# A change to a kernel

A Trainium2 kernel in raw Bass for eight cores. Each change is traced through the code before it is run; then its result is given, and at the end why.

## The inputs

From the reference program:

~~~python
kernel_name = 'mk_xattn_ffn_d2_seqx_r8_9bd6ae'
~~~

The reference program's inputs, by name, type and shape, before any split over the cores:

~~~text
x: float32 [16, 256, 128]
ctx_1024: float32 [16, 1601, 128]
mask_BxSxS2_ik1: int32 [16, 256, 1601]
mask_BxS_ik0: int32 [16, 256]
L0_xattn_Wq: float32 [16, 128, 8]
L0_xattn_bq: float32 [16, 8]
L0_xattn_Wk: float32 [16, 128, 8]
L0_xattn_bk: float32 [16, 8]
L0_xattn_Wv: float32 [16, 128, 8]
L0_xattn_bv: float32 [16, 8]
L0_xattn_Wo: float32 [128, 128]
L0_xattn_bo: float32 [128]
L0_ffn_gate_w: float32 [128, 4]
L0_ffn_gate_b: float32 [4]
L0_ffn_dp_w1: float32 [128, 64]
L0_ffn_dp_b1: float32 [64]
L0_ffn_dp_w2: float32 [64, 1]
L0_ffn_dp_b2: float32 [1]
L0_ffn_ew1: float32 [4, 128, 256]
L0_ffn_eb1: float32 [4, 256]
L0_ffn_ew2: float32 [4, 256, 128]
L0_ffn_eb2: float32 [4, 128]
L1_xattn_Wq: float32 [128, 1024]
L1_xattn_Wkv: float32 [128, 2048]
L1_xattn_Wout: float32 [1024, 128]
L1_xattn_bout: float32 [128]
L1_ffn_Wr: float32 [128, 16]
L1_ffn_Wg: float32 [16, 128, 64]
L1_ffn_Wu: float32 [16, 128, 64]
L1_ffn_Wd: float32 [16, 64, 128]
L1_ffn_Sg: float32 [128, 128]
L1_ffn_Su: float32 [128, 128]
L1_ffn_Sd: float32 [128, 128]
~~~

## The kernel

This version passes the check below. Parts that the changes do not touch are left out, as marked.

~~~python
from contextlib import ExitStack
import numpy as np
import concourse.bass as bass
from concourse import mybir
F32 = mybir.dt.float32
F16 = mybir.dt.float16
BF16 = mybir.dt.bfloat16
I32 = mybir.dt.int32
ALU = mybir.AluOpType
ACT = mybir.ActivationFunctionType
AX = mybir.AxisListType
P = 128
BANK = 512
CORES = 8
MASK_FILL = -1e30
# ... lines 16 to 28 left out
class Jobs:
# ... lines 30 to 36 left out
    def filled(self, job):
        return self.place[job] + 1
# ... lines 39 to 54 left out
def keep_warm(nc, bank, rows, columns, n):
    for _ in range(n):
        nc.tensor.matmul(bank, rows, columns, start=True, stop=True)
class Layernorm:
    def __init__(self, nc, ctx, sh, tag, split, turned=None, xn=None, x16=None):
        self.nc, self.sh, self.split, self.x16, self.whole = nc, sh, split, x16, x16 is None
        TT = sh.TT
# ... lines 62 to 72 left out
        self.s_xn = ctx.enter_context(nc.semaphore(f"{tag}_xn_tiles"))
# ... lines 74 to 78 left out
        nc, sh = self.nc, self.sh
# ... lines 80 to 90 left out
        nc, sh = self.nc, self.sh
# ... lines 92 to 112 left out
def cross_attention_0(nc, sh, a, B, SQ):
    ctx_in, mask_in = a["ctx_1024"], a["mask_BxSxS2_ik1"]
    Wq, bq, Wk, bk, Wv, bv, Wo, bo = (a["L0_xattn_" + n] for n in ("Wq", "bq", "Wk", "bk", "Wv", "bv", "Wo", "bo"))
    SK = ctx_in.shape[1]
    H, D, DK = Wq.shape
    G, HG, CP = 4, 4, 4
    KT = tiles(SK)
    NT = len(KT)
    CH = tiles(SK, BANK)
    NC = len(CH)
    U = G * NT
    UNITS = B * U
    QT = SQ // P
    TT = sh.TT
    assert HG * CP * DK == P and H == G * HG and H * DK == P and QT == 2 and B == 2
    INNER = a["L1_xattn_Wq"].shape[1]
    TB = BANK // P
    SLOTS, SCORES, LAG, PV_LAG, AHEAD = 5, 5, 2, 4, 2
    W = HG * DK
    K0_DIRECT = (0, 1)
    K0_PLACED = tuple((c,) for c in range(len(K0_DIRECT), NC))
    lead_in = [("ctxT", 0, 0), ("kd", 0, 0), ("q", 0, 0), ("mask", 0, 0), ("ctxT", 0, 1)]
# ... lines 135 to 137 left out
    for u, job in ((0, ("kd", 0, 1)), (1, ("mask", 0, 1)), (2, ("v", 0, 0)), (2, ("ctxT", 0, 2)), (3, ("k", 0, 2)),
                   (4, ("v", 0, 1)), (5, ("ctxT", 0, 3)), (5, ("k", 0, 0)), (6, ("mask", 0, 2)), (7, ("k", 0, 3)),
                   (8, ("k", 0, 1)), (9, ("v", 0, 2)), (9, ("q", 0, 1)), (10, ("mask", 0, 3)), (11, ("v", 0, 3))):
# ... lines 141 to 149 left out
    for c in range(NC):
        place(("mask", 1, c), 0, 3 * NT + 4 * c + 7) if c < 2 else place(("mask", 1, c), 1, 4 * c - 5)
        place(("v", 1, c), 0, 3 * NT + 4 * c + 8) if c < 1 else place(("v", 1, c), 1, 4 * c - 4)
    place(("y", 0), 1, PV_LAG + 2)
    order = lead_in + [j for u in range(UNITS) for j in at[u]] + [("y", B - 1)]
    jobs = Jobs([(j, "act" if j[:2] == ("ctxT", 0) and j[2] else "dve") for j in order], 2)
    q_jobs = [j for j in order if j[0] == "q"]
    def early(j):
# ... lines 158 to 165 stand in the diff
            return ctx.enter_context(nc.sbuf_tensor("a0_" + name, shape, dt))
        def ps(name, shape, dt=F32):
            return ctx.enter_context(nc.psum_tensor("a0_" + name, shape, dt))
        def sem(name):
            return ctx.enter_context(nc.semaphore("a0_" + name))
        w_in = sb("w_in", [D, 3, H, DK])
        wq_rows = sb("wq_rows", [D, G, CP, W])
# ... lines 173 to 183 stand in the diff
        ctx_rows = sb("ctx_rows", [P, NT, D])
        ctxT = [sb(f"ctxT{b}", [D, SK]) for b in range(B)]
        mask_i = sb("mask_i", [P, QT, SK], I32)
        fill = sb("fill", [P, QT, SK], BF16)
        fillT = sb("fillT", [P, NT, SQ], BF16)
        k_parts = [sb(f"k_parts{i}", [P, SK], F16) for i in range(2)]
        q_mix = sb("q_mix", [P, SQ], F16)
        k_op = [[sb(f"k_op{b}_{g}", [P, SK], F16) for g in range(G)] for b in range(B)]
        q_op = [[sb(f"q_op{b}_{g}", [P, HG, SQ], F16) for g in range(G)] for b in range(B)]
# ... lines 193 to 196 left out
        e = [sb(f"e{i}", [P, HG, SQ]) for i in range(SLOTS)]
        vn = [sb(f"vn{i}", [P, HG, 32]) for i in range(SLOTS)]
        attn = sb("attn", [P, G, SQ])
        yb = sb("yb", [P, QT, P])
        wq1_in = sb("wq1_in", [D, INNER])
        wkv1_in = sb("wkv1_in", [D, 2 * INNER])
        mask1_i = sb("mask1_i", [P, TT], I32)
        w_e1_in = sb("w_e1_in", list(sh.w_e1[0].shape))
        E0 = sh.b2_rows.shape[1]
# ... lines 206 to 226 stand in the diff
        s_ctx = sem("ctx_rest_in")
        s_mask_head = sem("mask_first_chunk_in")
        s_mask = sem("mask_rest_in")
# ... lines 230 to 236 stand in the diff
        s_fill = sem("fill_chunks")
        s_filled = sem("bank_filled")
        s_emptied = {"dve": sem("bank_emptied_dve"), "act": sem("bank_emptied_act")}
        s_hi = {"act": sem("hi_part_ready_act"), "dve": sem("hi_part_ready_dve")}
        s_k0 = [sem(f"k_placed_group0_{n}") for n in range(len(K0_PLACED))]
        s_k = [sem(f"k_placed_group{g}") for g in range(G)]
# ... lines 243 to 254 left out
        def wait_emptied(eng, job):
            who, count = jobs.emptied(job)
            eng.wait_ge(s_emptied[who], count)
        def wait_hi(eng, job):
            who = "act" if job in hi_by["act"] else "dve"
            eng.wait_ge(s_hi[who], hi_by[who].index(job) + 1)
# ... lines 261 to 279 left out
        def _(sp):
# ... lines 281 to 288 left out
            def load_mask(b, part, s):
                m = mask_in[b].rearrange("(t p) s -> p t s", p=P)
                sp.dma_start(mask_i[:, :, part], m[:, :, part]).then_inc(s, 16)
            def place_k(b, g, s0, r, s, copies=range(CP)):
# ... lines 293 to 313 stand in the diff
                wait_hi(sp, last)
                place_k(0, 0, s0, r, s_k0[n], (0, 2))
                wait_emptied(sp, last)
                place_k(0, 0, s0, r, s_k0[n], (1, 3))
                if n == len(K0_PLACED) - 2:
                    sp.wait_ge(s_filled, jobs.filled(("ctxT", 0, NC - 1)))
# ... lines 320 to 326 left out
            sp.wait_ge(s_fill, NC)
            load_mask(1, slice(0, BANK), s_mask_head)
            load_mask(1, slice(BANK, SK), s_mask)
            with nc.allow_non_contiguous_dma(reason="narrow weights, once"):
                for dst, src in late:
                    sp.dma_start(dst, src).then_inc(s_late, 16)
            wait_emptied(sp, ("k", 1, NC - 1))
            for g in range(1, G):
                sp.wait_ge(s_k[g], 16 * CP)
# ... lines 336 to 344 left out
        def _(pool):
            nc.gpsimd.memset(sh.ident[:, :], 0.0).then_inc(s_id, 1)
            pool.wait_ge(s_id, 1)
            nc.gpsimd.affine_select(out=sh.ident[:, :], in_=sh.ident[:, :], compare_op=ALU.not_equal, fill=1.0,
# ... lines 349 to 362 stand in the diff
            def place_q(job):
                _, b, g = job
                wait_emptied(pool, job)
                for i in range(HG):
                    nc.gpsimd.tensor_scalar(q_op[b][g][:, i, :], q_mix[:, :], head_rows[:, i:i + 1], 1.0,
                                            ALU.mult, ALU.mult).then_inc(s_qop, 1)
            def scaled_v(n):
# ... lines 370 to 378 left out
                nc.gpsimd.tensor_tensor(vn[slot][0:r, :, 0:DK],
                                        v[0:r, t, g * w:(g + 1) * w].rearrange("p (h k) -> p h k", h=HG),
                                        recip[slot][0:r, :].unsqueeze(2).to_broadcast([r, HG, DK]),
                                        ALU.mult).then_inc(s_vn, 1)
            def widen_wo():
                pool.wait_ge(s_wo, 32)
                pool.wait_ge(s_wide, 1)
                for g in range(G):
                    nc.gpsimd.tensor_scalar(wo_wide[:, g, :, 0:DK],
                                            wo_in[:, g * HG * DK:(g + 1) * HG * DK].rearrange("p (h k) -> p h k", h=HG),
                                            1.0, 1.0, ALU.mult, ALU.mult).then_inc(s_wide, 1)
            done = Steps()
            def rounded(dst, src):
                nc.gpsimd.tensor_scalar(dst, src, 1.0, 1.0, ALU.mult, ALU.mult).then_inc(s_prep, 1)
# ... lines 393 to 419 left out
            def scaled(src):
                def write():
                    nc.gpsimd.tensor_scalar(src, src, W_SCALE, 1.0, ALU.mult, ALU.mult).then_inc(s_prep, 1)
# ... lines 423 to 435 left out
            for b in range(B):
                for c in range(NC):
# ... lines 438 to 440 left out
            for pair, src, scale in ((sh.wk1, wkv1_in[:, 0:INNER], True), (sh.wv1, wkv1_in[:, INNER:], False),
                                     (sh.wq1, wq1_in[:, :], True)):
                if scale:
                    preparations.append(scaled(src))
# ... lines 445 to 459 stand in the diff
                if n == NT:
                    widen_wo()
                if n == U:
                    pool.wait_ge(s_late, 16 * len(late))
                    wait_emptied(pool, ("ctxT", B - 1, NC - 1))
# ... lines 465 to 467 left out
        def _(pe):
            def project(b, groups):
                out = bank[jobs.bank(("y", b))]
                for g in groups:
                    pe.wait_ge(s_att, b * G + g + 1)
# ... lines 473 to 477 left out
            def job(j, groups_done=0):
# ... lines 479 to 482 left out
                if j[0] == "ctxT":
                    _, b, c = j
                    pe.wait_ge(*((s_ctx, 16 * CTX_DMAS * (b + 1)) if c else (s_ctx_head, 16 * (b + 1))))
                    for t in range(4 * c, min(4 * c + 4, NT)):
                        r = KT[t][1]
                        mm = nc.tensor.transpose(bk_[:, (t % 4) * P:(t % 4) * P + r], ctx_rows[0:r, t, :],
                                                 sh.ident[0:r, 0:r])
                elif j[0] == "mask":
                    _, b, c = j
                    turned = bk_[:, :].bitcast(BF16)
                    pe.wait_ge(s_fill, b * NC + c + 1)
                    for t in range(4 * c, min(4 * c + 4, NT)):
                        s0, r = KT[t]
                        for q in range(QT):
                            at_ = (t % 4) * SQ + q * P
# ... lines 498 to 504 stand in the diff
                elif j[0] == "kd":
# ... lines 506 to 526 stand in the diff
                                              w_in[:, 2, :, :].rearrange("p h k -> p (h k)"), start=True, stop=True)
                elif j[0] == "wo":
                    pe.wait_ge(s_wide, 1 + G)
                    for g in range(G):
                        mm = nc.tensor.transpose(bk_[:, g * P:(g + 1) * P],
                                                 wo_wide[:, g, :, :].rearrange("p h k -> p (h k)"), sh.ident[:, :])
# ... lines 533 to 536 left out
                mm.then_inc(s_filled, 1)
            def scores(n):
# ... lines 539 to 541 left out
                if t == 0:
                    pe.wait_ge(s_qop, HG * (q_jobs.index(("q", b, g)) + 1))
# ... lines 544 to 546 left out
                elif b == g == 0 and t in [4 * chunks[0] for chunks in K0_PLACED]:
                    pe.wait_ge(s_k0[[4 * chunks[0] for chunks in K0_PLACED].index(t)], 16 * CP)
                elif t == 0:
                    pe.wait_ge(s_k[g], 16 * CP * (b + 1 if g else 1))
                if g == 0 and t % 4 == 0:
                    wait_emptied(pe, ("mask", b, t // 4))
# ... lines 553 to 562 left out
            def pv(n):
# ... lines 564 to 567 left out
                if t == 0 and n:
                    pe.wait_ge(s_att, b * G + g)
                for i in range(HG):
                    mm = nc.tensor.matmul(attn_acc[32 * i:32 * i + 32, g % 2, :], vn[n % SLOTS][0:r, i, :],
                                          e[n % SLOTS][0:r, i, :], start=(t == 0), stop=(t == NT - 1))
# ... lines 573 to 584 stand in the diff
                if n >= AHEAD:
                    scores(n)
                for j in at[n]:
                    job(j)
                if n >= PV_LAG:
                    pv(n - PV_LAG)
            for n in range(UNITS - PV_LAG, UNITS):
                pv(n)
                if n == UNITS - PV_LAG:
                    who, count = jobs.free(("y", B - 1))
                    pe.wait_ge(s_emptied[who], count)
                    wait_emptied(pe, ("wo",))
                    project(B - 1, range(G - 1))
            keep_warm(nc, score[0][:, 0, 0:P], sh.ident_bf[:, :], sh.ident_bf[:, :], 10)
# ... lines 599 to 605 stand in the diff
            if j[0] == "q" and q_jobs.index(j):
                eng.wait_ge(s_qop, HG * q_jobs.index(j))
            if j[0] == "k" and j[1]:
                for s in s_k0 + s_k[1:]:
                    eng.wait_ge(s, 16 * CP)
        @block.scalar
# ... lines 612 to 638 stand in the diff
                                         bias=bias).then_inc(s_hi["act"], 1)
                elif jobs.emptied(j)[0] == "act":
                    s0, r = CH[j[2]]
# ... lines 642 to 649 stand in the diff
                r = KT[n % U % NT][1]
                if n >= SLOTS:
                    act.wait_ge(s_pv, n - SLOTS + 1)
                for i in range(HG):
# ... lines 654 to 656 left out
                    ex = nc.scalar.activation(e[n % SLOTS][0:r, i, :], score[w % SCORES][0:r, i % 2, :], ACT.Exp,
                                              bias=neg_max[n % SLOTS][0:r, i:i + 1],
# ... lines 659 to 662 left out
        @block.vector
        def _(dve):
            dve.wait_ge(s_x, 16)
            for t in range(TT):
# ... lines 667 to 679 stand in the diff
                bk_ = bank[jobs.bank(j)]
                dve.wait_ge(s_filled, jobs.filled(j))
                if j[0] == "ctxT":
                    s0, r = CH[j[2]]
                    ins = nc.vector.tensor_copy(ctxT[j[1]][:, s0:s0 + r], bk_[:, 0:r])
                elif j[0] == "mask":
# ... lines 686 to 689 left out
                    if b:
                        dve.wait_ge(s_score, 2 * ((b - 1) * U + NT * (G - 1) + hi_))
                    ins = nc.vector.tensor_copy(fillT[0:r, lo:hi_, :],
                                                turned[0:r, 0:(hi_ - lo) * SQ].rearrange("p (t q) -> p t q", q=SQ))
                elif j[0] == "v":
# ... lines 695 to 700 stand in the diff
                                                  bv_all[0:r, :].unsqueeze(1).to_broadcast([r, hi_ - lo, P]), ALU.add)
                elif j[0] == "kd":
                    s0, r = CH[j[2]]
                    dve.wait_ge(s_kd_hi, j[2] + 1)
                    for c in (1, 3):
                        rows = slice(c * W, (c + 1) * W)
                        x = k_op[0][0][rows, s0:s0 + r]
                        ins = nc.vector.scalar_tensor_tensor(out=x, in0=bk_[rows, 0:r], scalar=bk_rep[rows, :], in1=x,
# ... lines 709 to 711 left out
                elif j[0] in "qk":
                    bias, N = bias_of(j)
                    hi = high_part(j)
                    if j in hi_by["dve"]:
                        target_free(dve, j)
                        nc.vector.tensor_scalar(hi, bk_[:, 0:N], bias, None, ALU.add).then_inc(s_hi["dve"], 1)
# ... lines 718 to 755 left out
            def copy_attn(bg):
                b, g = divmod(bg, G)
                dve.wait_ge(s_pv, (bg + 1) * NT)
                if b:
                    dve.wait_ge(s_filled, jobs.filled(("y", b - 1)))
                nc.vector.tensor_copy(attn[:, g, :], attn_acc[:, g % 2, :]).then_inc(s_att, 1)
            dve.wait_ge(s_id, 2)
# ... lines 763 to 772 stand in the diff
                maximum(n)
            for n in range(UNITS):
                if n >= NT and n % NT == PV_LAG:
# ... lines 776 to 783 stand in the diff
                    reciprocal(n - LAG)
            for n in range(UNITS - LAG, UNITS):
                reciprocal(n)
            copy_attn(B * G - 1)
            empty(("y", B - 1))
            dve.wait_ge(s_y, B * (1 + QT))
def moe_ffn_0(nc, sh):
    TT, DH = sh.TT, sh.DH
    D, E, HE = sh.w_e1[0].shape
    HC = HE // P
    N = E * HC
    CH = tiles(sh.ctx16[0][0].shape[1], BANK)
    NC = len(CH)
    assert HC == 2 and TT * P == BANK and TT * (DH + E) <= BANK
    HBANKS, HIDS, YBANKS, VBANKS = 3, 4, 2, 2
    with ExitStack() as ctx:
        def sb(name, shape, dt=F32):
            return ctx.enter_context(nc.sbuf_tensor("f0_" + name, shape, dt))
        def ps(name):
            return ctx.enter_context(nc.psum_tensor("f0_" + name, [P, BANK], F32))
        def sem(name):
            return ctx.enter_context(nc.semaphore("f0_" + name))
# ... lines 806 to 822 left out
        ln = Layernorm(nc, ctx, sh, "ln1", split=True, turned=hbank[HBANKS - 1][:, :])
# ... lines 824 to 842 left out
        def _(pe):
            def project(m):
# ... lines 845 to 909 left out
        def _(act):
            def copy_early(m):
                kind, n = early[m]
                act.wait_ge(s_vfilled, m + 1)
                if kind == "k":
                    s0, r = CH[n]
                    nc.scalar.activation(sh.k[0][0][:, s0:s0 + r], vbank[m % VBANKS][:, 0:r], ACT.Copy,
                                         scale=1.0 / W_SCALE).then_inc(s_khi, 1)
                else:
                    nc.scalar.activation(sh.v[:, n, 0:BANK], vbank[m % VBANKS][:, :], ACT.Copy).then_inc(s_v, 1)
            def rectify(n):
# ... lines 921 to 923 left out
                nc.scalar.activation(hid[n % HIDS][:, :], hbank[n % HBANKS][:, :], ACT.Relu,
                                     bias=sh.b_e1[:, n:n + 1]).then_inc(s_hid, 1)
# ... lines 926 to 1038 left out
def cross_attention_1(nc, sh, a, B, SQ):
    D, INNER = sh.wq1[0].shape
    TT = sh.TT
    DH = sh.DIM_HEAD
    HP = INNER // P
    SK = sh.ctx16[0][0].shape[1]
    KT = tiles(SK)
    NT = len(KT)
    CH = tiles(SK, BANK)
    NC = len(CH)
    QT = SQ // P
    U = HP * QT
    UNITS = B * U
    PAIRS1 = B * HP
    SLOTS, BANKS, QPAIRS = 4, 4, 4
# ... lines 1054 to 1061 left out
    for n, (b, half) in enumerate(((0, 1), (1, 0), (1, 1))):
        for t in range(NT):
            extra[2 + PER * n + PER * t // NT].append(("v", b, half, t))
    for n in range(1, PAIRS1):
        b, p = divmod(n, HP)
        extra[max(0, QT * n - 3)].append(("q", b, p))
        for c in range(NC):
            extra[0 if n == 1 else QT * n - 3 + c // 2].append(("k", b, p, c))
    extra[U + 1].append(("y", 0))
    def step(s):
        first, second = ([("t", s - 1, i, c) for c in range(NC)] if 1 <= s <= UNITS else [] for i in range(2))
        pv = [("pv", s - 2)] if s >= 2 else []
        half = [[("scores", s, k)] if s < UNITS else [] for k in range(2)]
# ... lines 1075 to 1082 stand in the diff
    def emptier(j):
        if j[0] == "t":
            return "dve" if j[2:] in ((0, 3), (1, 0), (1, 2)) else "act"
        return "act" if j[0] in ("k", "pv") else "dve"
    jobs = Jobs([(j, emptier(j)) for j in order], BANKS)
    q_jobs, k_jobs = ([j for j in order if j[0] == kind] for kind in "qk")
    with ExitStack() as ctx:
        def sb(name, shape, dt=F32):
            return ctx.enter_context(nc.sbuf_tensor("a1_" + name, shape, dt))
        def ps(name, shape, dt=F32):
            return ctx.enter_context(nc.psum_tensor("a1_" + name, shape, dt))
        def sem(name):
            return ctx.enter_context(nc.semaphore("a1_" + name))
# ... lines 1096 to 1110 left out
        score = ps("score", [P, NC * BANK])
        bank = [ps(f"bank{i}", [P, BANK]) for i in range(BANKS)]
        x16 = [sh.xnT[:, :].bitcast(F16)[:, i * B * SQ:(i + 1) * B * SQ] for i in range(2)]
        ln = Layernorm(nc, ctx, sh, "ln2", split=True, x16=x16, turned=score[:, 0:BANK],
                       xn=outT[:, 0:TT * P // SQ, :].rearrange("p h q -> p (h q)").rearrange("p (t d) -> p t d", t=TT))
        s_filled = sem("bank_filled")
# ... lines 1117 to 1145 left out
        def _(sp):
            with nc.allow_non_contiguous_dma(reason="narrow weights, once"):
# ... lines 1148 to 1150 left out
                for m, (i, k, n) in enumerate(gu_pieces):
                    if m >= 2:
                        sp.wait_ge(s_split, m - 1)
                    src = a["L1_ffn_" + ("Sg", "Su")[i]]
                    if k < PAIRS:
                        src = a["L1_ffn_" + ("Wg", "Wu")[i]][2 * k:2 * (k + n)].rearrange("e d f -> d e f")
# ... lines 1157 to 1161 left out
        def _(pe):
            def project(b, pairs, out):
# ... lines 1164 to 1170 left out
            def job(j):
                if jobs.free(j):
                    who, count = jobs.free(j)
                    pe.wait_ge(s_emptied[who], count)
                bk_ = bank[jobs.bank(j)]
                if j[0] == "q":
                    _, b, p = j
                    for n, (x, y) in enumerate(PASSES):
                        mm = nc.tensor.matmul(bk_[:, 0:SQ], sh.wq1[x][:, p * P:(p + 1) * P],
                                              x16[y][:, b * SQ:(b + 1) * SQ], start=(n == 0), stop=(n == 2))
                elif j[0] == "k":
                    _, b, p, c = j
                    s0, r = CH[c]
                    for n, (x, y) in enumerate(PASSES):
                        mm = nc.tensor.matmul(bk_[:, 0:r], sh.wk1[x][:, p * P:(p + 1) * P],
                                              sh.ctx16[b][y][:, s0:s0 + r], start=(n == 0), stop=(n == 2))
                elif j[0] == "v":
                    _, b, half, t = j
                    s0, r = KT[t]
                    w = slice(half * BANK, (half + 1) * BANK)
                    for i, (x, y) in enumerate(PASSES):
                        mm = nc.tensor.matmul(bk_[0:r, :], sh.ctx16[b][x][:, s0:s0 + r], sh.wv1[y][:, w],
                                              start=(i == 0), stop=(i == 2))
                elif j[0] == "t":
                    _, d, i, c = j
                    pe.wait_ge(s_norm, 2 * d + i + 1)
                    for t in range(4 * c, min(4 * c + 4, NT)):
                        s0, r = KT[t]
                        mm = nc.tensor.transpose(bk_[0:r, (t % 4) * P:(t % 4 + 1) * P],
                                                 e[(2 * d + i) % SLOTS][:, s0:s0 + r], sh.ident[:, :])
                elif j[0] == "pv":
                    _, d = j
                    b, p, q = unit(d)
                    wait_emptied(pe, ("t", d, 1, NC - 2))
                    wait_emptied(pe, ("t", d, 1, NC - 1))
                    wait_emptied(pe, ("v", b, p // (HP // 2), NT - 1))
                    for t in range(NT):
                        r = KT[t][1]
                        for i in range(2):
                            h = 2 * p + i
                            mm = nc.tensor.matmul(bk_[DH * i:DH * (i + 1), 0:P], v[0:r, t, h * DH:(h + 1) * DH],
                                                  eT[d % 2][i][0:r, t, :], start=(t == 0), stop=(t == NT - 1),
                                                  skip_group_check=True)
                elif j[0] == "y":
                    mm = project(j[1], range(HP), bk_)
                mm.then_inc(s_filled, 1)
            def scores(d, half):
# ... lines 1218 to 1225 left out
                for s0, r in CH[2 * half:2 * half + 2]:
                    for m, (x, y) in enumerate(PASSES):
                        for i in range(2):
                            rows = slice(DH * i, DH * (i + 1))
# ... lines 1230 to 1259 left out
        def _(act):
            ln.scalar(act)
            ln.scalar_out(act)
            def q_high(j):
# ... lines 1264 to 1268 left out
                nc.scalar.activation(qT[0][:, n % QPAIRS, :], bank[jobs.bank(j)][:, 0:SQ], ACT.Copy,
                                     scale=-1.0 / W_SCALE).then_inc(s_qhi, 1)
            def copy_k(j):
# ... lines 1272 to 1275 left out
                nc.scalar.activation(k_in[m % 2][:, 0:r], bank[jobs.bank(j)][:, 0:r], ACT.Copy,
                                     scale=1.0 / W_SCALE).then_inc(s_emptied["act"], 1)
            def copy_turned(j):
# ... lines 1279 to 1281 left out
                dst, src = turned(j)
# ... lines 1283 to 1314 left out
        def _(pool):
            done = Steps()
            def split_k(j):
# ... lines 1318 to 1323 left out
                src = k_in[m % 2][:, 0:r]
# ... lines 1325 to 1328 left out
            def split_gu(m):
                def write():
                    i, k, n = gu_pieces[m]
                    src = w_gu_in[m % 2][:, 0:n, :]
# ... lines 1333 to 1368 left out
        def _(dve):
            def empty(j):
                dve.wait_ge(s_filled, jobs.filled(j))
                bk_ = bank[jobs.bank(j)]
                if j[0] == "y":
                    add_to_resid(j[1], bk_)
                elif j[0] == "q":
                    n = j[1] * HP + j[2]
                    dve.wait_ge(s_qhi, n + 1)
                    hi, lo = (x[:, n % QPAIRS, :] for x in qT)
                    nc.vector.scalar_tensor_tensor(out=lo, in0=bk_[:, 0:SQ], scalar=-1.0 / W_SCALE, in1=hi,
                                                   op0=ALU.mult, op1=ALU.subtract).then_inc(s_emptied["dve"], 1)
                elif j[0] == "v":
                    _, b, half, t = j
                    if b:
                        dve.wait_ge(s_filled, jobs.filled(("pv", U // 2 * (half + 1) - 1)))
                    r = KT[t][1]
                    nc.vector.tensor_copy(v[0:r, t, half * BANK:(half + 1) * BANK], bk_[0:r, :]).then_inc(s_emptied["dve"], 1)
                else:
                    if j[1] >= 2:
                        dve.wait_ge(s_filled, jobs.filled(("pv", j[1] - 2)))
                    dst, src = turned(j)
                    nc.vector.tensor_copy(dst, src).then_inc(s_emptied["dve"], 1)
# ... lines 1392 to 1441 left out
def moe_ffn_1(nc, sh, out):
    TT, E, F = sh.TT, sh.order.shape[1], sh.F
    D = sh.w_gu[0].shape[0]
# ... lines 1445 to 1450 left out
    with ExitStack() as ctx:
        def sb(name, shape, dt=F32):
            return ctx.enter_context(nc.sbuf_tensor("f1_" + name, shape, dt))
        def ps(name):
            return ctx.enter_context(nc.psum_tensor("f1_" + name, [P, BANK], F32))
        def sem(name):
            return ctx.enter_context(nc.semaphore("f1_" + name))
# ... lines 1458 to 1474 left out
        ln = Layernorm(nc, ctx, sh, "ln3", split=True)
# ... lines 1476 to 1492 left out
        block = ctx.enter_context(nc.Block())
        HALF = TT // 2
        def slot(n):
# ... lines 1496 to 1501 stand in the diff
            for n in range(N - LAST):
                pool.wait_ge(s_hi, n + 1)
                hi, lo = hid[n % HIDS]
# ... lines 1505 to 1514 left out
        def _(pe):
            def gate_up(n):
# ... lines 1517 to 1519 left out
                for k, dst in enumerate((gbank[n % RING], ubank[n % RING])):
                    for i, (w, x) in enumerate(PASSES):
                        if n + k == 0 and i < 2:
                            pe.wait_ge(*((ln.s_hi, 1) if i == 0 else (ln.s_lo, 1)))
# ... lines 1524 to 1526 left out
            def router():
                pe.wait_ge(ln.s_out, 1)
# ... lines 1529 to 1602 left out
        def _(dve):
# ... lines 1604 to 1630 left out
            for k in range(TOP):
                src = left if k else prob
# ... lines 1633 to 1677 left out
def program(nc, a, out):
    B, SQ, D = a["x"].shape
    SK = a["ctx_1024"].shape[1]
    TT = B * SQ // P
# ... lines 1682 to 1686 left out
        def sb(name, shape, dt=F32):
            return ctx.enter_context(nc.sbuf_tensor(name, shape, dt))
        sh = Shared()
        sh.TT, sh.DH, sh.F, sh.PAIRS, sh.DIM_HEAD = TT, DH, F, E1 * F // P, 64
        sh.resid = sb("resid", [P, TT, D])
        sh.xnT = sb("xnT", [D, B * SQ])
        sh.stats = sb("stats", [P, TT, 6])
        sh.ident = sb("ident", [P, P])
        sh.unused, sh.tables_brought = sb("unused", [P, 16]), 0
        sh.ident_bf = sb("ident_bf", [P, P], BF16)
        sh.ctx_space = [[sb(f"ctx16_{b}_{i}", [D, SK + SK % 2], F16) for i in range(2)] for b in range(B)]
        sh.ctx16 = [[x[:, 0:SK] for x in pair] for pair in sh.ctx_space]
        sh.wq1, sh.wk1, sh.wv1 = ([sb(f"{x}_{i}", [D, INNER], F16) for i in range(2)] for x in ("wq1", "wk1", "wv1"))
        sh.w_out1 = sb("w_out1", [P, INNER // P, D])
        sh.b_out1 = sb("b_out1", [P, D])
        sh.mask_fill = sb("mask_fill", [P, TT])
# ... lines 1703 to 1723 left out
        sh.w_gu = [sb(f"w_gu{i}", [D, 2, sh.PAIRS + 1, P], F16) for i in range(2)]
        sh.w_d = sb("w_d", [P, sh.PAIRS + 1, D])
        sh.w_router1 = sb("w_router1", [D, E1])
        sh.select = sb("select", [P, TT, E1, F], F16)
        sh.order = sb("order", [P, E1])
        sh.ident16 = sb("ident16", [P, P], F16)
# ... lines 1730 to 1749 left out
~~~

## The check

Each version is built for the chip and then run in the instruction-level simulator with its race detector on. The run must end, and the outputs must be finite and agree with the reference within bounds. A version can fail by a data race, a semaphore race, a deadlock, NaN or inf, wrong values, a read of memory that it has not written, or a refusal by the build. The simulator fills memory that was never written with NaN and refuses most reads of bytes that still belong to an earlier tile.

## Change 1, to the kernel above

~~~diff
--- before.py
+++ after.py
@@ -158,8 +158,8 @@
         return j in lead_in or j[:2] == ("k", 0)
     hi_by = {"act": [j for j in order if j[0] in "qk" and early(j)],
              "dve": [j for j in order if j[0] in "qk" and not early(j)]}
-    fill_at = {0: (0, 1), 3: (0, 2), 6: (0, 3)}
-    fill_at |= {NT + 17 + 2 * c: (1, c) for c in range(NC)}
+    fill_at = {1: (0, 2), 4: (0, 3)}
+    fill_at |= {NT + 15 + 2 * c: (1, c) for c in range(NC)}
     CTX_DMAS = 2 if SK % P else 1
     with ExitStack() as ctx:
         def sb(name, shape, dt=F32):
@@ -173,11 +173,13 @@
         wo_in = sb("wo_in", [P, P])
         wo_wide = sb("wo_wide", [P, G, HG, 32])
         wo_T = sb("wo_T", [P, G, P])
-        bk_col = sb("bk_col", [P, 1])
-        bk_rep = sb("bk_rep", [P, 1])
-        bq_raw = sb("bq_raw", [P, G])
+        bq_in = sb("bq_in", [G, W])
+        bk_in = sb("bk_in", [1, P])
+        bq_rows = sb("bq_rows", [G, CP, W])
+        bk_rows = sb("bk_rows", [1, CP, W])
+        bias_cols = sb("bias_cols", [P, G + 2])
+        bq_cols, bk_rep, bk_col = bias_cols[:, 0:G], bias_cols[:, G:G + 1], bias_cols[:, G + 1:G + 2]
         wk_rows = sb("wk_rows", [D, CP, W])
-        bq_cols = sb("bq_cols", [P, G])
         head_rows = sb("head_rows", [P, HG])
         bv_all = sb("bv_all", [P, P])
         bo_all = sb("bo_all", [P, P])
@@ -206,21 +208,24 @@
         b2_in = sb("b2_in", [1, E0, D])
         b2_low = [sb(f"b2_low{i}", [1, E0, D], BF16) for i in range(2)]
         score = [ps(f"score{i}", [P, HG // 2, SQ]) for i in range(SCORES)]
+        w_stage = [x[0:H, :, :].rearrange("h a b -> h (a b)") for x in e[2:5]]
+        w_turned = [x[:, :, :].rearrange("p h q -> p (h q)")[:, 0:P] for x in score[0:3]]
+        bias_turned = score[3][:, :, :].rearrange("p h q -> p (h q)")[:, 0:G + 2]
         attn_acc = ps("attn_acc", [P, 2, SQ])
         bank = [ps(f"bank{i}", [P, BANK]) for i in range(2)]
         ln = Layernorm(nc, ctx, sh, "ln0", split=False, turned=score[SCORES - 1][:, :, :].rearrange("p h q -> p (h q)"))
         s_x = sem("x_in")
-        s_wk = sem("k_weights_in")
-        s_wq = sem("q_weights_in")
-        s_wk_head = sem("k_weights_group0_in")
-        s_wq_head = sem("q_weights_group0_in")
-        s_b = sem("k_biases_in")
-        s_bk_rep = sem("k_biases_group0_in")
-        s_bq_in = sem("q_biases_in")
-        s_wk_rows = sem("wk_rows_written")
+        s_w_in = [sem(f"weights_in_{i}") for i in range(3)]
+        s_w_turned = [sem(f"weights_turned_{i}") for i in range(3)]
+        s_w = [sem(f"weights_placed_{i}") for i in range(3)]
+        s_b = sem("qk_biases_in")
+        s_bv = sem("v_biases_in")
+        s_b_turned = sem("qk_biases_turned")
+        s_b_cols = sem("qk_biases_placed")
+        s_wk_first = sem("wk_rows_written")
+        s_wq_first = sem("wq_rows_group0_written")
         s_kd = sem("k_direct_first_lo_ready")
         s_kd_hi = sem("k_direct_hi_ready")
-        s_wv = sem("v_weights_in")
         s_wo = sem("output_weights_in")
         s_late = sem("later_weights_in")
         s_ctx_head = sem("ctx_first_chunk_in")
@@ -230,7 +235,7 @@
         s_stats = sem("x_stats_done")
         s_const = sem("const_steps")
         s_wq_rows = sem("wq_rows_written")
-        s_bq = sem("bq_cols_written")
+        s_b_rows = sem("bias_rows_written")
         s_zero = sem("vn_zeroed")
         s_wide = sem("wo_wide_steps")
         s_id = sem("ident_steps")
@@ -293,21 +298,19 @@
                 for c in copies:
                     sp.dma_start(k_op[b][g][W * c:W * c + W, s0:s0 + r],
                                  k_parts[c % 2][W * g:W * g + W, s0:s0 + r]).then_inc(s, 16)
+            def load_w(i, w):
+                sp.dma_start(w_stage[i], w.rearrange("h d k -> h (d k)")).then_inc(s_w_in[i], 16)
             sp.dma_start(sh.resid[:, :, :], a["x"].rearrange("b (q p) d -> p (b q) d", p=P)).then_inc(s_x, 16)
+            load_w(1, Wk)
+            load_w(0, Wq)
             load_ctx(0)
-            with nc.allow_non_contiguous_dma(reason="narrow weights, once"):
-                sp.dma_start(w_in[:, 1, 0:HG, :], Wk[0:HG].rearrange("h d k -> d h k")).then_inc(s_wk_head, 16)
-                sp.dma_start(w_in[:, 0, 0:HG, :], Wq[0:HG].rearrange("h d k -> d h k")).then_inc(s_wq_head, 16)
+            sp.dma_start(bq_in[:, :], bq.rearrange("(g h) k -> g (h k)", g=G)).then_inc(s_b, 16)
+            sp.dma_start(bk_in[:, :], bk.rearrange("(o h) k -> o (h k)", o=1)).then_inc(s_b, 16)
             load_mask(0, slice(0, BANK), s_mask_head)
             load_ctx_rest(0)
-            with nc.allow_non_contiguous_dma(reason="narrow weights, once"):
-                sp.dma_start(w_in[:, 1, HG:, :], Wk[HG:].rearrange("h d k -> d h k")).then_inc(s_wk, 16)
-                sp.dma_start(w_in[:, 0, HG:, :], Wq[HG:].rearrange("h d k -> d h k")).then_inc(s_wq, 16)
-                sp.dma_start(bk_col[:, :], bk.rearrange("h (k o) -> (h k) o", o=1)).then_inc(s_b, 16)
-            with nc.allow_non_contiguous_dma(reason="narrow weights, once"):
-                sp.dma_start(w_in[:, 2, :, :], Wv.rearrange("h d k -> d h k")).then_inc(s_wv, 16)
-                sp.dma_start(bv_all[:, :], bv.rearrange("(o h) k -> o (h k)", o=1).to_broadcast([P, P])).then_inc(s_wv, 16)
+            load_w(2, Wv)
             load_mask(0, slice(BANK, SK), s_mask)
+            sp.dma_start(bv_all[:, :], bv.rearrange("(o h) k -> o (h k)", o=1).to_broadcast([P, P])).then_inc(s_bv, 16)
             for n, chunks in enumerate(K0_PLACED):
                 last = ("k", 0, chunks[-1])
                 s0, r = CH[chunks[0]][0], sum(CH[c][1] for c in chunks)
@@ -349,14 +352,18 @@
                                     base=0, pattern=[[-1, P]], channel_multiplier=1).then_inc(s_id, 1)
             pool.wait_ge(s_id, 2)
             nc.gpsimd.tensor_scalar(sh.ident_bf[:, :], sh.ident[:, :], 1.0, 1.0, ALU.mult, ALU.mult).then_inc(s_id, 1)
-            def repeated(dst, which, g, scale, s):
-                src = w_in[:, which, g * HG:(g + 1) * HG, :].rearrange("d h k -> d (h k)")
-                nc.gpsimd.tensor_scalar(dst, src.unsqueeze(1).to_broadcast([D, CP, W]), scale, 1.0,
-                                        ALU.mult, ALU.mult).then_inc(s, 1)
-            pool.wait_ge(s_wk_head, 16)
-            repeated(wk_rows[:, :, :], 1, 0, 1.0, s_wk_rows)
-            pool.wait_ge(s_wq_head, 16)
-            repeated(wq_rows[:, 0, :, :], 0, 0, 0.125, s_wq_rows)
+            def fill_chunk(b, c):
+                s0, r = CH[c]
+                pool.wait_ge(*((s_mask, 16 * (b + 1)) if c else (s_mask_head, 16 * (b + 1))))
+                if b and c == 0:
+                    pool.wait_ge(s_filled, jobs.filled(("mask", b - 1, NC - 1)))
+                nc.gpsimd.tensor_scalar(fill[:, :, s0:s0 + r], mask_i[:, :, s0:s0 + r], 0.0, MASK_FILL,
+                                        ALU.is_equal, ALU.mult).then_inc(s_fill, 1)
+            pool.wait_ge(s_b, 32)
+            nc.gpsimd.tensor_scalar(bk_rows[:, :, :], bk_in[:, 0:W].unsqueeze(1).to_broadcast([1, CP, W]), 1.0, 1.0,
+                                    ALU.mult, ALU.mult).then_inc(s_b_rows, 1)
+            nc.gpsimd.tensor_scalar(bq_rows[:, :, :], bq_in[:, :].unsqueeze(1).to_broadcast([G, CP, W]), 0.125, 1.0,
+                                    ALU.mult, ALU.mult).then_inc(s_b_rows, 1)
             for x in vn:
                 nc.gpsimd.memset(x[:, :, :], 0.0).then_inc(s_zero, 1)
             nc.gpsimd.memset(wo_wide[:, :, :, :], 0.0).then_inc(s_wide, 1)
@@ -445,15 +452,21 @@
                 for k in range(INNER // BANK):
                     preparations += split_w1(pair, src, k)
             assert len(preparations) <= U
+            fill_chunk(0, 0)
             pool.wait_ge(s_const, 1)
             place_q(("q", 0, 0))
+            fill_chunk(0, 1)
+            pool.wait_ge(s_w[0], 1)
+            for g in range(1, G):
+                src = w_in[:, 0, g * HG:(g + 1) * HG, :].rearrange("d h k -> d (h k)")
+                nc.gpsimd.tensor_scalar(wq_rows[:, g, :, :], src.unsqueeze(1).to_broadcast([D, CP, W]), 0.125, 1.0,
+                                        ALU.mult, ALU.mult).then_inc(s_wq_rows, 1)
             pool.wait_ge(s_zero, SLOTS)
-            pool.wait_ge(s_wq, 16)
-            for g in range(1, G):
-                repeated(wq_rows[:, g, :, :], 0, g, 0.125, s_wq_rows)
             for n in range(UNITS):
                 b, u = divmod(n, U)
                 scaled_v(n)
+                if n in fill_at:
+                    fill_chunk(*fill_at[n])
                 for job in at[n + 1] if n + 1 < UNITS else []:
                     if job[0] == "q":
                         place_q(job)
@@ -498,7 +511,7 @@
                             mm = nc.tensor.transpose(turned[0:r, at_:at_ + P], fill[:, q, s0:s0 + r], sh.ident_bf[:, :])
                 elif j[0] == "q":
                     _, b, g = j
-                    pe.wait_ge(s_wq_rows, g + 1)
+                    pe.wait_ge(*((s_wq_rows, g) if g else (s_wq_first, 1)))
                     pe.wait_ge(ln.s_out, 1)
                     mm = nc.tensor.matmul(bk_[:, 0:SQ], wq_rows[:, g, :, :].rearrange("d c w -> d (c w)"),
                                           sh.xnT[:, b * SQ:(b + 1) * SQ], start=True, stop=True)
@@ -506,21 +519,20 @@
                     _, b, c = j
                     s0, r = CH[c]
                     wait_emptied(pe, ("ctxT", b, c))
-                    pe.wait_ge(s_wk_rows, 1)
+                    pe.wait_ge(s_wk_first, 1)
                     mm = nc.tensor.matmul(bk_[:, 0:r], wk_rows[:, :, :].rearrange("d c w -> d (c w)"),
                                           ctxT[b][:, s0:s0 + r], start=True, stop=True)
                 elif j[0] == "k":
                     _, b, c = j
                     s0, r = CH[c]
                     wait_emptied(pe, ("ctxT", b, c))
-                    pe.wait_ge(s_wk_head, 16)
-                    pe.wait_ge(s_wk, 16)
+                    pe.wait_ge(s_w[1], 1)
                     mm = nc.tensor.matmul(bk_[:, 0:r], w_in[:, 1, :, :].rearrange("d h k -> d (h k)"),
                                           ctxT[b][:, s0:s0 + r], start=True, stop=True)
                 elif j[0] == "v":
                     _, b, c = j
                     wait_emptied(pe, ("ctxT", b, c))
-                    pe.wait_ge(s_wv, 32)
+                    pe.wait_ge(s_w[2], 1)
                     for t in range(4 * c, min(4 * c + 4, NT)):
                         s0, r = KT[t]
                         mm = nc.tensor.matmul(bk_[0:r, (t % 4) * P:(t % 4 + 1) * P], ctxT[b][:, s0:s0 + r],
@@ -573,12 +585,32 @@
                 mm.then_inc(s_pv, 1)
             pe.wait_ge(s_id, 3)
             keep_warm(nc, attn_acc[:, 0, 0:P], sh.ident_bf[:, :], sh.ident_bf[:, :], 20)
+            def turn_w(i):
+                pe.wait_ge(s_w_in[i], 16)
+                rows = w_stage[i].rearrange("h (d k) -> h k d", k=DK)
+                for k in range(DK):
+                    mm = nc.tensor.transpose(w_turned[i][:, k * H:(k + 1) * H], rows[:, k, :], sh.ident[0:H, 0:H])
+                mm.then_inc(s_w_turned[i], 1)
+            def turn_biases():
+                pe.wait_ge(s_b_rows, 2)
+                nc.tensor.transpose(bias_turned[:, 0:G], bq_rows[:, :, :].rearrange("g c w -> g (c w)"), sh.ident[0:G, 0:G])
+                nc.tensor.transpose(bias_turned[:, G:G + 1], bk_rows[:, :, :].rearrange("g c w -> g (c w)"),
+                                    sh.ident[0:1, 0:1])
+                nc.tensor.transpose(bias_turned[:, G + 1:G + 2], bk_in[:, :], sh.ident[0:1, 0:1]).then_inc(s_b_turned, 1)
+            turn_w(1)
+            turn_w(0)
             job(lead_in[0])
-            keep_warm(nc, attn_acc[:, 0, 0:P], sh.ident_bf[:, :], sh.ident_bf[:, :], 8)
+            turn_biases()
+            keep_warm(nc, attn_acc[:, 0, 0:P], sh.ident_bf[:, :], sh.ident_bf[:, :], 6)
             ln.tensor(pe)
-            for j in lead_in[1:]:
+            for j in lead_in[1:-1]:
                 job(j)
-            keep_warm(nc, attn_acc[:, 0, 0:P], sh.ident_bf[:, :], sh.ident_bf[:, :], 6)
+            turn_w(2)
+            job(lead_in[-1])
+            keep_warm(nc, attn_acc[:, 0, 0:P], sh.ident_bf[:, :], sh.ident_bf[:, :], 4)
+            for i in range(3):
+                pe.wait_ge(s_w[i], 1)
+            pe.wait_ge(s_b_cols, 1)
             for n in range(AHEAD):
                 scores(n)
             for n in range(UNITS):
@@ -599,7 +631,7 @@
             job(("y", B - 1), groups_done=G - 1)
             keep_warm(nc, score[0][:, 0, 0:P], sh.ident_bf[:, :], sh.ident_bf[:, :], 16)
         def bias_of(j):
-            return (bq_cols[:, j[2]:j[2] + 1], SQ) if j[0] == "q" else (bk_col[:, 0:1], CH[j[2]][1])
+            return (bq_cols[:, j[2]:j[2] + 1], SQ) if j[0] == "q" else (bk_col, CH[j[2]][1])
         def high_part(j):
             return q_mix[:, :] if j[0] == "q" else k_parts[0][:, CH[j[2]][0]:CH[j[2]][0] + CH[j[2]][1]]
         def target_free(eng, j):
@@ -612,27 +644,26 @@
         def _(act):
             act.wait_ge(s_id, 2)
             bring_table(nc, sh, ACT.Sqrt)
-            with nc.allow_non_contiguous_dma(reason="narrow biases, once"):
-                for c in range(CP):
-                    act.dma_start(bk_rep[c * W:(c + 1) * W, :],
-                                  bk[0:HG].rearrange("h (k o) -> (h k) o", o=1)).then_inc(s_bk_rep, 16)
-                for c in range(CP):
-                    act.dma_start(bq_raw[c * W:(c + 1) * W, :],
-                                  bq.rearrange("(g h) k -> (h k) g", g=G)).then_inc(s_bq_in, 16)
             ln.scalar(act)
+            def repeat_group0(dst, i, scale, s):
+                act.wait_ge(s_w_turned[i], 1)
+                src = w_turned[i].rearrange("d (k h) -> d h k", k=DK)[:, 0:HG, :]
+                nc.scalar.activation(dst.rearrange("d c (h k) -> d c h k", h=HG),
+                                     src.unsqueeze(1).to_broadcast([D, CP, HG, DK]), ACT.Copy, scale=scale).then_inc(s, 1)
+            def place_w(i):
+                act.wait_ge(s_w_turned[i], 1)
+                nc.scalar.activation(w_in[:, i, :, :], w_turned[i].rearrange("d (k h) -> d h k", k=DK),
+                                     ACT.Copy).then_inc(s_w[i], 1)
             def empty(j):
                 if j[0] == "kd":
                     s0, r = CH[j[2]]
                     act.wait_ge(s_filled, jobs.filled(j))
-                    act.wait_ge(s_bk_rep, 16 * CP)
+                    act.wait_ge(s_b_cols, 1)
                     nc.scalar.activation(k_op[0][0][:, s0:s0 + r], bank[jobs.bank(j)][:, 0:r], ACT.Identity,
-                                         bias=bk_rep[:, 0:1]).then_inc(s_kd_hi, 1)
+                                         bias=bk_rep).then_inc(s_kd_hi, 1)
                 elif j in hi_by["act"]:
                     act.wait_ge(s_filled, jobs.filled(j))
-                    if j[0] == "q":
-                        act.wait_ge(s_bq, 1)
-                    else:
-                        act.wait_ge(s_b, 16)
+                    act.wait_ge(s_b_cols, 1)
                     target_free(act, j)
                     bias, N = bias_of(j)
                     nc.scalar.activation(high_part(j), bank[jobs.bank(j)][:, 0:N], ACT.Identity,
@@ -642,8 +673,14 @@
                     act.wait_ge(s_filled, jobs.filled(j))
                     nc.scalar.activation(ctxT[j[1]][:, s0:s0 + r], bank[jobs.bank(j)][:, 0:r],
                                          ACT.Copy).then_inc(s_emptied["act"], 1)
-            for j in lead_in:
+            repeat_group0(wk_rows[:, :, :], 1, 1.0, s_wk_first)
+            repeat_group0(wq_rows[:, 0, :, :], 0, 0.125, s_wq_first)
+            place_w(1)
+            place_w(0)
+            for j in lead_in[:-1]:
                 empty(j)
+            place_w(2)
+            empty(lead_in[-1])
             for n in range(UNITS):
                 for j in at[n - 1] if n else []:
                     empty(j)
@@ -667,13 +704,6 @@
                 nc.vector.bn_stats(sh.stats[:, t, :], sh.resid[:, t, :]).then_inc(s_stats, 1)
             dve.wait_ge(s_stats, TT)
             ln.vector(dve)
-            def fill_chunk(b, c):
-                s0, r = CH[c]
-                dve.wait_ge(*((s_mask, 16 * (b + 1)) if c else (s_mask_head, 16 * (b + 1))))
-                if b and c == 0:
-                    dve.wait_ge(s_filled, jobs.filled(("mask", b - 1, NC - 1)))
-                nc.vector.tensor_scalar(fill[:, :, s0:s0 + r], mask_i[:, :, s0:s0 + r], 0.0, MASK_FILL,
-                                        ALU.is_equal, ALU.mult).then_inc(s_fill, 1)
             def empty(j):
                 if jobs.emptied(j)[0] != "dve":
                     return
@@ -695,6 +725,7 @@
                     _, b, c = j
                     lo, hi_ = 4 * c, min(4 * c + 4, NT)
                     r = KT[hi_ - 1][1]
+                    dve.wait_ge(s_bv, 16)
                     if b:
                         dve.wait_ge(s_vn, (b - 1) * U + NT * (G - 1) + hi_)
                     ins = nc.vector.tensor_tensor(v[0:r, lo:hi_, :], bk_[0:r, 0:(hi_ - lo) * P].rearrange("p (t d) -> p t d", d=P),
@@ -763,10 +794,9 @@
             nc.vector.tensor_reduce(head_rows[:, :], sh.ident[:, :].rearrange("p (c h k) -> p h c k", c=CP, h=HG),
                                     AX.XY, ALU.add).then_inc(s_const, 1)
             empty(lead_in[0])
+            dve.wait_ge(s_b_turned, 1)
+            nc.vector.tensor_copy(bias_cols[:, :], bias_turned).then_inc(s_b_cols, 1)
             ln.vector_out(dve)
-            dve.wait_ge(s_bq_in, 16 * CP)
-            nc.vector.tensor_scalar(bq_cols[:, :], bq_raw[:, :], 0.125, None, ALU.mult).then_inc(s_bq, 1)
-            fill_chunk(0, 0)
             for j in lead_in[1:]:
                 empty(j)
             for n in range(AHEAD):
@@ -776,8 +806,6 @@
                     copy_attn(n // NT - 1)
                 if n >= AHEAD:
                     maximum(n)
-                if n in fill_at:
-                    fill_chunk(*fill_at[n])
                 for j in at[n - 1] if n else []:
                     empty(j)
                 if n >= LAG:
@@ -1075,8 +1103,8 @@
         v, k, other = ([j for j in extra[s] if j[0] in kind] for kind in ("v", "k", "qy"))
         if s == UNITS + 1:
             return pv + [("project", HP - 1, HP)]
-        end = [("project", 0, HP - 1)] if s == UNITS else []
-        return [*half[0], *pv, *v, *k, *other, *half[1], *first, *second, *end]
+        most = [("project", 0, HP - 1)] if s == UNITS else []
+        return [*half[0], *most, *pv, *v, *k, *other, *half[1], *first, *second]
     steps = [step(s) for s in range(STEPS)]
     lead_in = [("v", 0, 0, V_EARLY), ("v", 0, 0, V_EARLY + 1), ("q", 0, 0), ("v", 0, 0, V_EARLY + 2)]
     order = lead_in + [j for todo in steps for j in todo if j[0] in ("t", "v", "k", "q", "pv", "y")]
@@ -1496,6 +1524,7 @@
             return n - 1 if n else N - 1
         @block.gpsimd
         def _(pool):
+            pool.wait_ge(ln.s_xn, TT)
             nc.gpsimd.tensor_scalar(w_d[0][:, :, :], sh.w_d[:, :, :], 1.0, 1.0, ALU.mult, ALU.mult).then_inc(s_wd, 1)
             pool.wait_ge(s_wd, 1)
             nc.gpsimd.tensor_tensor(w_d[1][:, :, :], sh.w_d[:, :, :], w_d[0][:, :, :], ALU.subtract).then_inc(s_wd, 1)
~~~

### Trace

1. The diff, in order.
   - `fill_at`: mask fills move to other trips.
   - Biases: `bq_in`, `bk_in`, `bq_rows`, `bk_rows` and one `bias_cols` [128, 6] replace `bk_col`, `bk_rep`, `bq_raw`, `bq_cols`.
   - Aliases: `w_stage` over `e[2:5]`, `w_turned` over `score[0:3]`, `bias_turned` over `score[3]`; new semaphores.
   - SP: whole-row weight and bias loads.
   - Pool: `fill_chunk`, bias rows, `wq_rows` for groups 1 to 3.
   - PE: `turn_w`, `turn_biases`, waits on `s_w_in`, `s_w`, `s_b_cols`.
   - ACT: `repeat_group0`, `place_w`.
   - DVE: `s_bv` wait, `bias_cols` copy, fills removed.
   - Second attention: `project(0, HP-1)` moves earlier in step `UNITS`.
   - Last phase: Pool waits `ln.s_xn`.

2. Shapes. `HG * CP * DK == P` gives DK = 8, `H * DK == P` gives H = 16, W = 32. `D` is the x width, and `xnT` is [D, B*SQ]; `b2_in` and `attn` fix D = 128 only indirectly, but `w.rearrange("h d k -> h (d k)")` must fit `e` rows of HG*SQ = 4*256 = 1024 floats, which is 128*8. It fits exactly with D = 128. Each row is contiguous, so dropping the non-contiguous guard matters little here.

3. Is the weight layout kept? `turn_w` transposes `rows[:, k, :]`, a [16, 128] block, into columns k*16 to k*16+15. Thus `w_turned[d, k*16+h] = W[h, d, k]`; k = 0 fills columns 0-15, k = 7 fills 112-127, 512 bytes of a 2 KiB bank. `place_w` reads it as `"d (k h) -> d h k"` into `w_in[:, i, h, k]`. `repeat_group0` takes h = 0..3 over CP copies, with 0.125 for q. Its operand is one partition dim plus three free dims. The values agree with the old ones.

4. Biases. `bq_rows[g, c, w] = 0.125 * bq[g, w]`; the transpose gives column g, row c*32+w, which is the old `bq_cols`. `bk_rows` yields the repeated group 0, `bk_in` the whole vector; columns 4 and 5 match `bk_rep` and `bk_col`. Pool waits `s_b` 32, the full total of the two DMAs, so neither can be half landed. PE waits `s_b_rows` 2 and reaches `bk_in` through the same chain. All six columns are written before the DVE copy waits `s_b_turned` 1.

5. Does the staging collide with `e`? ACT writes `e[2]` at n = 2, long after its own `place_w(i)`, which waited `s_w_turned[i]`; that increment sits on the last transpose of the stage. The Trainium skill (TensorE page) states that matmuls complete in program order, so the earlier seven are done too. `e[4]`, read by `turn_w(2)`, is covered by `place_w(2)`.

6. Do score banks collide? A score tensor is 2*256*4 = 2048 bytes, one bank. PE writes bank 1, then 0, later 2; ACT reads each only after its increment. DVE reads `score[3]`, and the layernorm uses `score[4]`. Before `scores(0)`, PE waits all three `s_w` and `s_b_cols`. `repeat_group0` reads banks 1 and 0 before `place_w` on ACT, and PE also waits `s_wk_first` and `s_wq_first` in the kd and q jobs. Every earlier reader of these banks is therefore finished.

7. Bias readers on DVE. Could the kd emptying read `bk_rep` stale, as a pointer scalar written by the same engine? It waits `s_kd_hi`, which ACT raises only after `act.wait_ge(s_b_cols, 1)`. The copy is complete by then, and later q and k work follows this.

8. Lead-in deadlock. Banks go ctxT 0, kd 1, q 0, mask 1, ctxT(0,1) 0. PE: `turn_w(1)`, `turn_w(0)`, ctxT, biases, layernorm, kd, q, mask, `turn_w(2)`, last ctxT. ACT: repeats, places 1 and 0, kd, q, `place_w(2)`, ctxT. `place_w(2)` needs the mask job issued; that needs `s_fill` 1 from Pool and kd's bank emptied by DVE, whose ACT half precedes. Pool's first fill needs only `s_mask_head` and, ahead of it on Pool, `s_b` and Pool's own `s_id`. DVE's `bias_cols` copy precedes `ln.vector_out`, and PE turns biases before `ln.tensor`. No cycle closes.

9. Fill on Pool. Chunks (0,0) and (0,1) come before the loop, (0,2) after `scaled_v(1)`, (0,3) after `scaled_v(4)`. Mask jobs sit at trips 1, 6 and 10. At PE trip 10 the Pool needs the reciprocal of unit 4, done by DVE in trip 6, and V chunk 1, issued in trip 4; n = 4 meets no slot reuse. For b = 1 the fills run at NT+15, +17, +19, +21, ahead of jobs starting at 3*NT+7. SP reloads `mask_i` after `s_fill` 4; chunk (1,0) waits the last b = 0 mask job, and PE order covers the earlier ones. Both operands are SBUF, so the ban on Pool touching PSUM is not met.

10. Removed waits. `s_wv` 32 covered Wv and bv; now PE waits `s_w[2]` and DVE waits `s_bv` before adding `bv_all`. q jobs for g = 1..3 wait `s_wq_rows` g, and Pool writes exactly three. k jobs wait `s_w[1]`. Pool reads `w_in` for q after `s_w[0]`. Each replacement reaches its reader.

11. Space. New rows cost 128+512+512+512+24 bytes against about 40 removed, under 2 KiB; PSUM gains no tensor. Semaphores grow by 6 net.

12. Second attention. At s = `UNITS` the list was pv(UNITS-2), t jobs of `UNITS-1`, project; now project is first. Pairs 0..HP-2 end with unit `UNITS-3`, whose pv was issued in step `UNITS-1`, so its data does not depend on later PE work. Does project's destination still hold scores of unit `UNITS-1`? The t jobs waited `s_norm` for that unit, an order that formerly preceded project. The destination and its waits are left out, so this cannot be settled; no printed line shows an unordered write. `project` is not in `order`, so job numbering does not change.

13. Last phase. `pool.wait_ge(ln.s_xn, TT)` waits on the per-tile semaphore `{tag}_xn_tiles`. Its increments are left out; the name and TT agree, and no printed line makes the layernorm wait for Pool's `w_d`.

14. Weighing. The riskiest printed access is the reuse of `score[0:4]` as transpose targets, closed by PE's waits on `s_w` and `s_b_cols`. The moved project carries the remaining doubt, a possible race on the score banks. No printed fault is found, so the forecast is a pass.

Verdict before the run: it passes the check (chance of passing: 66 in 100).

### Result

The version passed the check. It also gave the right result on a Trainium2 chip.

## Why change 1 passed

A near version failed with a data race:

~~~text
RaceCondition: Single-core race (core 0)
READ(a0_bv_all) without proper synchronization with prior op WRITE(a0_bv_all) that updates a0_v_biases_in to 16, but this READ only waited on a0_v_biases_in >= 0. The prior op is SDMA packets on HWDGE queue of SP (qSPDynamicHW) engines 0,1,2,3,4,5,6,7,8,9,10,11,12,13,14,15 (#11 on engine 0).
Prior Instruction I-63 :  SP DMACopy out=[dt.float32@a0_bv_all_set:[[128, 128], [1, 128]]] in=[dt.float32@in_L0_xattn_bv_set:[[0, 128], [1, 128]]] queue=qSPDynamicHW mode=Copy oob_is_err=True cce_op=AluOpType.bypass single_packet=False ant_dge_precooked=True  update:S[a0_v_biases_in]+=16
[cut]
~~~

From that version to this one:

~~~diff
--- before.py
+++ after.py
@@ -726,4 +726,5 @@
                     lo, hi_ = 4 * c, min(4 * c + 4, NT)
                     r = KT[hi_ - 1][1]
+                    dve.wait_ge(s_bv, 16)
                     if b:
                         dve.wait_ge(s_vn, (b - 1) * U + NT * (G - 1) + hi_)
~~~

One place where the change could break was `bv_all`. In the kernel before change 1, Wv and bv both raised `s_wv`, and the PE `v` job waited `s_wv` 32. DVE, waiting for that job's `s_filled`, was thereby ordered after both loads.

Change 1 drops that wait. Wv now reaches PE through `w_stage`, `turn_w(2)`, `place_w(2)` and `s_w[2]`, a chain that says nothing about bv. bv is a separate SP transfer with its own `s_bv`, issued after the mask load, and only `dve.wait_ge(s_bv, 16)` in the DVE `v` branch orders it before the add that uses `bv_all[0:r, :]`. A single DMA raises `s_bv`, so 16 is its full count.

The near version differs by that line alone. Its message names I-63, the SP DMACopy that writes `a0_bv_all` and updates `a0_v_biases_in` to 16, and a READ that waited on it `>= 0`. The reader's instruction is cut off; it is likely the `tensor_tensor` under the added line.

The deciding rule is in the message: a read needs proper synchronization with the prior write, as by a wait for the write's count, its own or another engine's that reaches it. The Trainium skill's DMA page agrees that only the full 16 means the data landed, and that completion is not FIFO per issuing engine; waits on the loads that SP issued before bv do not stand in. The near version on a chip: not run.

The trace in hindsight. The forecast was right. Step 10 decided it: "`s_wv` 32 covered Wv and bv; now PE waits `s_w[2]` and DVE waits `s_bv`". The near run confirms that this wait is needed.

Recounted and correct: 1688 bytes added against 40 removed, 16 semaphores added against 10 removed (net 6), and the reciprocal of unit 4 in trip 6. 

Step 8 takes its bank sequence from `Jobs`, whose body is left out. Step 12 left the destination of the moved `project` open, and step 13 the increments of `ln.s_xn`. The pass settles both for this version in the simulator: no race and no deadlock was reported. The chip run gave the right result.

To carry over. When a change splits a semaphore that covered two DMAs, list every reader of each destination, including readers that were ordered only through another engine's wait, and find the wait for the full count that now reaches each one.
